# A change to a kernel

A Trainium2 kernel in Tile. Each change is traced through the code before it is run; then its result is given, and at the end why.

## The inputs

The reference program's inputs, by name, type and shape:

~~~text
x: float32 [64, 64, 512]
cond_1024: float32 [64, 256]
L0_cond_W3: float32 [256, 512]
L0_cond_b3: float32 [512]
L0_cond_W2: float32 [512, 512]
L0_cond_b2: float32 [512]
L0_ffn_W_base: float32 [512, 512]
L0_ffn_b_base: float32 [512]
L0_ffn_A_s: float32 [512, 16]
L0_ffn_B_s: float32 [16, 512]
L0_ffn_A_r: float32 [6, 512, 16]
L0_ffn_B_r: float32 [6, 16, 512]
L0_ffn_W_router: float32 [512, 6]
L0_ffn_b_router: float32 [6]
~~~

## The kernel

This version passes the check below.

~~~python
from contextlib import ExitStack
from types import SimpleNamespace
import concourse.bass as bass
import concourse.tile as tile
from concourse import mybir
from concourse.bass import ts
from concourse.masks import make_identity
from concourse._compat import with_exitstack
F32 = mybir.dt.float32
AF = mybir.ActivationFunctionType
ALU = mybir.AluOpType
AX = mybir.AxisListType
PSUM = bass.MemoryType.PSUM
P = 128
B, N, D, Q = 64, 64, 512, 256
E, R, TOP_K = 6, 16, 2
T = B * N
TB = 512
NB = T // (2 * TB)
BB = 2 * TB // N
NH = N // 2
NS = TB // P
NC = D // P
KH = NC // 2
DH = D // 2
NQ = Q // P
CHUNKS = (0, 2, 1, 3)
R2 = TB // 2
G = E + 1
GR = G * R
HC = GR + E
GB = GR + 1
@with_exitstack
def adaln_ffn(ctx: ExitStack, tc: tile.TileContext, xa, x0, x1, head, w3, w2, wb, a, bcat, bb, br, outT):
    nc = tc.nc
    const = ctx.enter_context(tc.tile_pool(name="const", bufs=1))
    xpool = ctx.enter_context(tc.tile_pool(name="x", bufs=3))
    mid = ctx.enter_context(tc.tile_pool(name="mid", bufs=1))
    tmp = ctx.enter_context(tc.tile_pool(name="tmp", bufs=1))
    small = ctx.enter_context(tc.tile_pool(name="small", bufs=1))
    ps_p = ctx.enter_context(tc.tile_pool(name="ps_p", bufs=6, space=PSUM))
    ps_h = ctx.enter_context(tc.tile_pool(name="ps_h", bufs=1, space=PSUM))
    xs, vs, ss = {}, {}, {}
    pair_tags = ("u", "u22", "u21", "u12")
    def temps(name):
        return {n: tmp.tile([P, KH, TB], F32, tag=n, name=f"{n}_{name}") for n in pair_tags}
    def load_x(k):
        xs[k] = xpool.tile([P, NC, 2, TB], F32, tag="x", name=f"x_{k}")
        for c in CHUNKS:
            nc.sync.dma_start(xs[k][:, c].rearrange("p h t -> p (h t)"), x1[k, c])
    def first_rows(c):
        return xs[0][:, c].rearrange("p (g h n) -> p g h n", g=2 if c else 4, h=2)
    def loaded(src, shape, name):
        t = const.tile(shape, F32, tag=name, name=name)
        nc.sync.dma_start(t, src)
        return t
    def load_weight(src, name):
        t = const.tile([P, NC, D], F32, tag=name, name=name)
        for c in range(NC):
            nc.sync.dma_start(t[:, c, :], src[ts(c, P), :])
        return t
    NH0 = NQ * B + 2 * NC
    head_sb = const.tile([P, NH0 + NQ * P], F32, tag="head_sb", name="head_sb")
    cond_sb = head_sb[:, : NQ * B].rearrange("p (c b) -> p c b", c=NQ)
    b3_sb, b2_sb = (head_sb[:, NQ * B + n * NC : NQ * B + (n + 1) * NC] for n in range(2))
    w3_sb = const.tile([P, NC - 1, NQ, P], F32, tag="w3_sb", name="w3_sb")
    w3_of = [head_sb[:, NH0:].rearrange("p (c f) -> p c f", c=NQ)] + [w3_sb[:, f] for f in range(NC - 1)]
    w2_sb = const.tile([P, NC, D], F32, tag="w2_sb", name="w2_sb")
    xs[0] = xpool.tile([P, NC, 2 * TB], F32, tag="x", name="x_0")
    ones = nc.const_aps.tensor(1.0, (P, TB), mybir.dt.bfloat16)
    scratch = const.tile([P, 1], F32, tag="scratch", name="scratch")
    def load_x0(c, g):
        nc.sync.dma_start(xs[0][:, c, ts(g, TB)], x0[2 * c + g - 1])
    def load_xa(n):
        nc.sync.dma_start(xs[0][:, 0, ts(n, TB // 2)], xa[n])
    def load_w2(c):
        nc.sync.dma_start(w2_sb[:, c, :], w2[ts(c, P), :])
    nc.sync.dma_start(head_sb, head)
    nc.scalar.activation(scratch, ones[:, :1], AF.Relu)
    load_xa(0)
    load_w2(0)
    load_xa(1)
    nc.sync.dma_start(w3_sb, w3)
    for c in range(1, NC):
        load_x0(c, 0)
        load_w2(c)
        load_x0(c - 1, 1)
    load_x0(NC - 1, 1)
    a_sb = loaded(a, [P, NC, HC], "a_sb")
    br_sb = loaded(br.partition_broadcast(P), [P, E], "br_sb")
    wb_sb = load_weight(wb, "wb_sb")
    bcat_sb = const.tile([GB, D], F32, tag="bcat_sb", name="bcat_sb")
    nc.sync.dma_start(bcat_sb[:GR], bcat)
    load_x(1)
    nc.sync.dma_start(bcat_sb[GR:], bb)
    ident = const.tile([P, P], F32, tag="ident", name="ident")
    make_identity(nc, ident)
    tri = const.tile([P, E, E], F32, tag="tri", name="tri")
    nc.gpsimd.memset(tri, 0.0)
    for e in range(1, E):
        nc.gpsimd.memset(tri[:, e, :e], 1.0)
    def weight_sums(w, name):
        b11, b12 = w[:, :KH, :DH], w[:, :KH, DH:]
        b21, b22 = w[:, KH:, :DH], w[:, KH:, DH:]
        all_t = const.tile([P, 4, KH, DH], F32, tag=name, name=name)
        t = [all_t[:, i] for i in range(4)]
        steps = [
            lambda: nc.vector.tensor_tensor(t[0], b12, b11, ALU.subtract),
            lambda: nc.vector.tensor_tensor(t[1], b22, t[0], ALU.subtract),
            lambda: nc.vector.tensor_tensor(t[2], b22, b12, ALU.subtract),
            lambda: nc.vector.tensor_tensor(t[3], b21, t[1], ALU.subtract),
        ]
        return {1: b11, 2: b21, 3: b22, 4: t[3], 5: t[0], 6: t[1], 7: t[2], "sums": all_t}, steps
    def inner_weight_side(it, b, engine=nc.vector):
        return [
            lambda: engine.tensor_tensor(it[:, 0], b(0, 1), b(0, 0), ALU.subtract),
            lambda: engine.tensor_tensor(it[:, 1], b(1, 1), it[:, 0], ALU.subtract),
            lambda: engine.tensor_tensor(it[:, 2], b(1, 1), b(0, 1), ALU.subtract),
            lambda: engine.tensor_tensor(it[:, 3], b(1, 0), it[:, 1], ALU.subtract),
        ]
    def inner_weights(w, t, groups):
        low = w.rearrange("p (o k) m -> p o k m", k=KH)
        place, steps = {}, []
        for it, outer, engine in groups:
            if outer == (1, 2):
                b = lambda c, m: low[:, :, c, ts(m, P)]
            elif outer == (3,):
                b = lambda c, m: t[3][:, c, ts(m, P)].unsqueeze(1)
            else:
                step = 3 // (len(outer) - 1)
                b = lambda c, m, step=step: t["sums"][:, ::step, c, ts(m, P)]
            place.update((o, (it, n)) for n, o in enumerate(outer))
            steps.append(inner_weight_side(it, b, engine))
        def side(o, n):
            b = {1: t[o][:, 0, :P], 2: t[o][:, 1, :P], 3: t[o][:, 1, P:]}
            it, i = place[o]
            return b[n] if n in b else it[:, {5: 0, 6: 1, 7: 2, 4: 3}[n], i]
        return side, steps
    def product(ps, i, j, w, s, start=True):
        for c in range(KH):
            nc.tensor.matmul(
                ps, w[i][:, c, ts(j, P)], s[i][:, c, :], start=start and c == 0, stop=c == KH - 1,
                skip_group_check=True,
            )
    q_sb = const.tile([P, NC, B], F32, tag="q_sb", name="q_sb")
    def idle(n):
        p = ps_p.tile([P, TB], F32, tag="pp", name="idle")
        for _ in range(n):
            nc.tensor.matmul(p, ones[:, :P], ones, start=True, stop=True)
    def embed(fs, name):
        pq = ps_h.tile([P, len(fs), B], F32, tag="ph", name=name)
        for n, f in enumerate(fs):
            for c in range(NQ):
                nc.tensor.matmul(
                    pq[:, n], w3_of[f][:, c], cond_sb[:, c, :], start=(c == 0), stop=(c == NQ - 1)
                )
        for n, f in enumerate(fs):
            nc.scalar.activation(q_sb[:, f, :], pq[:, n], AF.Relu, bias=b3_sb[:, f : f + 1])
    def modulate(k):
        vs[k] = v = xs[k]
        vsum = small.tile([P, NC, BB], F32, tag="vsum", name=f"vsum_{k}")
        nq = small.tile([P, NC, BB], F32, tag="nq", name=f"nq_{k}")
        def sums(c, half):
            bs = ts(half, BB // 2)
            xc = v[:, c].rearrange("p h (b n) -> p b h n", n=NH)[:, bs]
            q = q_sb[:, c, ts(k, BB)]
            if half == 0 and c == CHUNKS[0]:
                nc.vector.tensor_scalar(nq, q_sb[:, :, ts(k, BB)], float(N), None, ALU.mult)
            nc.vector.tensor_reduce(vsum[:, c, bs], xc, AX.XY, ALU.add)
            nc.vector.tensor_tensor(vsum[:, c, bs], vsum[:, c, bs], q[:, bs], ALU.mult)
        def batch(c, b):
            x = v[:, c, :, ts(b, NH)]
            nc.scalar.activation(x, x, AF.Identity, bias=vsum[:, c, b : b + 1], scale=nq[:, c, b : b + 1])
        return ({c: [lambda c=c, n=n: sums(c, n) for n in range(2)] for c in CHUNKS},
                {c: [lambda c=c, b=b: batch(c, b) for b in range(BB)] for c in CHUNKS})
    def batches_of(c, lo, hi):
        x = first_rows(c)
        n = BB // x.shape[1]
        x = x[:, lo // n, :, lo % n * NH : (lo % n + hi - lo) * NH]
        return x.rearrange("p h (b n) -> p h b n", n=NH)
    def batch_sums(vsum, c, lo, hi):
        n = min(hi - lo, BB // first_rows(c).shape[1])
        for b in range(lo, hi, n):
            xc = batches_of(c, b, b + n).rearrange("p h b n -> p b h n")
            nc.vector.tensor_reduce(vsum[:, c, b : b + n], xc, AX.XY, ALU.add)
    def modulate_group(v, vsum, c, lo, hi):
        nb = hi - lo
        batch_sums(vsum, c, lo, hi)
        xc = batches_of(c, lo, hi)
        vc = v[:, c, :, lo * NH : hi * NH].rearrange("p h (b n) -> p h b n", n=NH)
        sc = vsum[:, c, lo:hi]
        for h in range(2):
            nc.vector.scalar_tensor_tensor(
                vc[:, h], xc[:, h], float(N), sc.unsqueeze(2).to_broadcast([P, nb, NH]), ALU.mult, ALU.add
            )
        q = q_sb[:, c, lo:hi].unsqueeze(1).unsqueeze(3).to_broadcast([P, 2, nb, NH])
        nc.vector.tensor_tensor(vc, vc, q, ALU.mult)
    def modulate_scalar(v, vsum, nq, c, lo, hi):
        batch_sums(vsum, c, lo, hi)
        nc.vector.tensor_scalar(nq[:, c, lo:hi], q_sb[:, c, lo:hi], float(N), None, ALU.mult)
        nc.vector.tensor_tensor(vsum[:, c, lo:hi], vsum[:, c, lo:hi], q_sb[:, c, lo:hi], ALU.mult)
        for b in range(lo, hi):
            nc.scalar.activation(
                v[:, c, :, ts(b, NH)], batches_of(c, b, b + 1)[:, :, 0], AF.Identity,
                bias=vsum[:, c, b : b + 1], scale=nq[:, c, b : b + 1],
            )
    def row_sums(a, name, cols=slice(0, TB)):
        all_s = mid.tile([P, 4, KH, TB], F32, tag=name, name=name)
        s = [all_s[:, i, :, cols] for i in range(4)]
        a11, a12, a21, a22 = a[:, :KH, 0, cols], a[:, KH:, 0, cols], a[:, :KH, 1, cols], a[:, KH:, 1, cols]
        def steps(c=slice(0, KH), fourth=nc.vector):
            return [
                lambda: nc.vector.tensor_tensor(s[0][:, c], a21[:, c], a22[:, c], ALU.add),
                lambda: nc.vector.tensor_tensor(s[1][:, c], s[0][:, c], a11[:, c], ALU.subtract),
                lambda: nc.vector.tensor_tensor(s[2][:, c], a11[:, c], a21[:, c], ALU.subtract),
                lambda: fourth.tensor_tensor(s[3][:, c], a12[:, c], s[1][:, c], ALU.subtract),
            ]
        return {1: a11, 2: a12, 3: s[3], 4: a22, 5: s[0], 6: s[1], 7: s[2], "sums": all_s}, steps
    behind = []
    def fill(n):
        for _ in range(min(n, len(behind))):
            for step in behind.pop(0):
                step()
    def prepare(k, also=()):
        if k == NB:
            return
        sums, batches = modulate(k)
        made = []
        def row_step(c, n):
            if not made:
                ss[k], row_steps = row_sums(vs[k], "s")
                made.extend(row_steps(slice(c, c + 1)) for c in range(KH))
            made[c][n]()
        early, late = ([lambda c=c, n=n: row_step(c, n) for n in range(4)] for c in range(KH))
        c0, c1, c2, c3 = CHUNKS
        pairs = [batches[c][b : b + 2] for c in CHUNKS for b in range(0, BB, 2)]
        for places, steps in (((4, 4 if k == 1 else 5), sums[c1]), ((16, 16), sums[c2]), ((19, 20), sums[c3]),
                              ((25, 27, 29, 31), early)):
            for n, step in zip(places, steps):
                pairs[n].insert(0, step)
        for n, step in enumerate(also):
            pairs[n if n < 4 else 12 + n].append(step)
        behind.extend([step] for step in sums[c0])
        behind.extend(pairs)
        behind.extend([step] for step in late + prepare_inner(k))
    def inner_row_steps(to, a, engine=nc.vector):
        return [
            lambda: engine.tensor_tensor(to(0), a(0, 1), a(1, 1), ALU.add),
            lambda: engine.tensor_tensor(to(1), to(0), a(0, 0), ALU.subtract),
            lambda: engine.tensor_tensor(to(2), a(0, 0), a(0, 1), ALU.subtract),
            lambda: engine.tensor_tensor(to(3), a(1, 0), to(1), ALU.subtract),
        ]
    def prepare_inner(k):
        s = {}
        def places():
            s["sums"] = mid.tile([P, 4, 4, R2], F32, tag="inner_s", name=f"inner_s_{k}")
            s["first"] = mid.tile([P, 4, 1, R2], F32, tag="inner_s1", name=f"inner_s1_{k}")
        def late_places():
            s["two"] = mid.tile([P, 4, 1, R2], F32, tag="inner_s1", name=f"inner_two_{k}")
            late = mid.tile([P, 4, KH, TB], F32, tag="sy", name=f"inner_late_{k}").rearrange("p n k t -> p (n k t)")
            s["four"] = late[:, : 4 * R2].rearrange("p (n o t) -> p n o t", n=4, o=1)
            s["e3"] = late[:, 4 * R2 : 8 * R2].rearrange("p (j t) -> p j t", j=KH)
        steps = lambda g, a, engine=nc.vector: inner_row_steps(lambda n: s[g][:, n], a, engine)
        of = lambda h: lambda c, r: vs[k][:, KH + c, h, ts(r, R2)].unsqueeze(1)
        where = {1: ("first", 0), 2: ("two", 0), 4: ("four", 0), 5: ("sums", 0), 6: ("sums", 1), 7: ("sums", 2),
                 3: ("sums", 3)}
        def side(o, n):
            a = ss[k][o]
            direct = {1: a[:, 0, :R2], 2: a[:, 1, :R2], 4: a[:, 1, R2:]}
            if n in direct:
                return direct[n]
            g, i = where[o]
            return s[g][:, {5: 0, 6: 1, 7: 2, 3: 3}[n], i]
        inner[k] = dict(s=side, e3=lambda: s["e3"], places=late_places,
                        late=steps("two", of(0), nc.gpsimd) + steps("four", of(1), nc.gpsimd))
        first = steps("first", lambda c, r: vs[k][:, c, 0, ts(r, R2)].unsqueeze(1))
        first.insert(0, places)
        return first + steps("sums", lambda c, r: ss[k]["sums"][:, :, c, ts(r, R2)])
    def relu(y, f, h, src, cols=slice(0, TB)):
        nc.scalar.activation(y[:, f, h, cols], src, AF.Relu, bias=b2_sb[:, f : f + 1])
    def first_mixed(y):
        vs[0] = v = xpool.tile([P, NC, 2, TB], F32, tag="x", name="v_0")
        vsum = small.tile([P, NC, BB], F32, tag="vsum", name="vsum_0")
        nq = small.tile([P, NC, BB], F32, tag="nq", name="nq_0")
        half, cols = BB // 2, BB // 2 * NH
        other = slice(cols, TB)
        s, s_steps = row_sums(v, "s", other)
        def part(p, c, f, lo, hi):
            nc.tensor.matmul(
                p[:, :, lo * NH : hi * NH], w2_sb[:, c, ts(f, P)], v[:, c, :, lo * NH : hi * NH],
                start=(c == 0 and lo == 0), stop=(c == NC - 1), skip_group_check=True,
            )
        def without_sums(c):
            for j in range(KH):
                nc.tensor.matmul(
                    px[:, j], w2_sb[:, c, ts(j, P)], v[:, c, 0, other],
                    start=(c == 0 and j == 0), stop=(c % KH == KH - 1),
                    skip_group_check=True,
                )
        idle(8)
        embed([0], "pq0")
        idle(2)
        p0 = [ps_p.tile([P, 2, cols], F32, tag="pp", name=f"py_{f}") for f in range(NC)]
        px = ps_p.tile([P, KH, cols], F32, tag="pp", name="yx_0")
        p1 = mid.tile([P, 4, 1, R2], F32, tag="inner_s1", name="p1_0").rearrange("p n o t -> p (n o t)")
        p1 = p1[:, : KH * cols].rearrange("p (j t) -> p j t", j=KH)
        for c in range(NC):
            pieces = ((0, half // 2), (half // 2, half)) if c == 0 else ((0, half),)
            for lo, hi in pieces:
                modulate_group(v, vsum, c, lo, hi)
                for f in range(NC):
                    part(p0[f], c, f, lo, hi)
                if c == 0 and lo == 0:
                    embed(range(1, NC), "pq")
            if c > 0:
                modulate_scalar(v, vsum, nq, c - 1, half, BB)
            if c == KH:
                for n in range(KH):
                    without_sums(n)
        nc.scalar.copy(p1, px)
        modulate_scalar(v, vsum, nq, NC - 1, half, BB)
        for f in range(NC):
            nc.scalar.activation(y[:, f, :, :cols], p0[f], AF.Relu, bias=b2_sb[:, f : f + 1])
        for c in range(KH, NC):
            without_sums(c)
        load_x(2)
        for step in t2_steps + inner_steps[:4] + s_steps():
            step()
        prepare(1, tb_steps + inner_steps[4:])
        fill(1)
        pairs = temps(0)
        for j in range(KH):
            relu(y, j, 0, px[:, j], other)
        banks = [ps_p.tile([P, KH, cols], F32, tag="pp", name=f"y{n}_0") for n in "ywz"]
        for j in range(KH):
            f1, f2 = j, KH + j
            temp = lambda n: pairs[n][:, j, :cols]
            py, pw, pz = (p[:, j] for p in banks)
            u, r, r1, r2 = temp("u"), temp("u22"), temp("u21"), temp("u12")
            product(py, 6, j, t2, s, start=j == 0)
            nc.vector.tensor_tensor(u, py, p1[:, j], ALU.add)
            product(pw, 5, j, t2, s, start=j == 0)
            nc.vector.tensor_tensor(r, pw, u, ALU.add)
            product(pz, 7, j, t2, s, start=j == 0)
            nc.vector.tensor_tensor(r, pz, r, ALU.add)
            relu(y, f2, 1, r, other)
            fill(1)
            product(pw, 3, j, t2, s, start=False)
            nc.vector.tensor_tensor(r2, pw, u, ALU.add)
            relu(y, f2, 0, r2, other)
            fill(1)
            product(pz, 4, j, t2, s, start=False)
            nc.vector.tensor_tensor(r1, pz, u, ALU.add)
            relu(y, f1, 1, r1, other)
            fill(1)
    def first_inner(k, y):
        order = (1, 5, 6, 7, 2, 3, 4)
        prepare(k + 1)
        t_side, s_side = inner_t, inner[k]["s"]
        inner[k]["places"]()
        pairs, e3 = temps(k), inner[k]["e3"]()
        p1, p5, u, v7 = (pairs[n] for n in ("u", "u22", "u21", "u12"))
        plus = {1: None, 5: None, 6: p1, 7: u, 2: p1, 3: e3, 4: v7}
        out = {1: p1, 5: p5, 6: u, 7: v7, 2: p1, 3: e3, 4: v7}
        lo, hi = slice(0, TB // 2), slice(TB // 2, TB)
        bank = {}
        add = lambda o, a, b: nc.vector.tensor_tensor(o, a, b, ALU.add)
        def open_banks(t):
            for n in "ab":
                bank[n, t] = ps_p.tile([P, TB], F32, tag="pp", name=f"i{n}_{k}_{t}")
        def q(n, t):
            o = order[t]
            b, cols = {1: ("a", lo), 2: ("a", lo), 5: ("a", hi), 3: ("a", hi), 6: ("b", lo), 7: ("b", hi), 4: ("b", hi)}[n]
            nc.tensor.matmul(
                bank[b, t][:, cols], t_side(o, n), s_side(o, n), start=n == 1, stop=True,
                skip_group_check=True,
            )
        def seed_y(t):
            nc.scalar.copy(bank["b", t][:, lo], bank["a", t][:, lo])
        def seed_z(t):
            nc.scalar.copy(bank["b", t][:, hi], bank["b", t][:, lo])
        def take_w5(t):
            o = order[t]
            r, w5 = out[o][:, 1, hi], bank["a", t][:, hi]
            if plus[o] is None:
                nc.scalar.copy(r, w5)
            else:
                add(r, w5, plus[o][:, 1, hi])
        def take_u(t):
            o = order[t]
            c, y = out[o][:, 1, lo], bank["b", t][:, lo]
            if plus[o] is None:
                nc.scalar.copy(c, y)
            else:
                add(c, y, plus[o][:, 1, lo])
        def take_22(t):
            r = out[order[t]][:, 1, hi]
            add(r, bank["b", t][:, hi], r)
        def take_1(t):
            o = order[t]
            a, c, e = bank["a", t], out[o], plus[o]
            if e is c:
                add(c[:, :, lo], a.rearrange("p (j t) -> p j t", j=KH), c[:, :, lo])
                return
            if e is None:
                nc.scalar.copy(c[:, 0, lo], a[:, lo])
            else:
                add(c[:, 0, lo], a[:, lo], e[:, 0, lo])
            add(c[:, 1, lo], a[:, hi], c[:, 1, lo])
        def take_21(t):
            o = order[t]
            c, z, e = out[o][:, 0, hi], bank["b", t][:, hi], plus[o]
            if e is None:
                nc.scalar.copy(c, z)
            else:
                add(c, z, e[:, 0, hi])
        def relus(c, f, h, cols=slice(0, TB), js=range(KH)):
            for j in js:
                relu(y, f + j, h, c[:, j, cols], cols)
        open_banks(0)
        open_banks(1)
        for t in range(2):
            q(1, t)
            q(5, t)
            seed_y(t)
            take_w5(t)
        q(2, 0)
        q(6, 0)
        take_u(0)
        seed_z(0)
        q(3, 0)
        q(6, 1)
        take_u(1)
        seed_z(1)
        q(7, 0)
        take_22(0)
        q(2, 1)
        for step in inner[k]["late"]:
            step()
        fill(2)
        for t in range(2, 7):
            open_banks(t)
            take_1(t - 2)
            q(1, t)
            q(5, t)
            seed_y(t)
            q(4, t - 2)
            take_21(t - 2)
            q(7, t - 1)
            take_22(t - 1)
            if t > 2:
                take_u(t - 1)
            take_w5(t)
            fill(1)
            q(3, t - 1)
            q(6, t)
            seed_z(t)
            if t > 2:
                q(2, t - 1)
            if order[t - 2] == 6:
                for cols in (hi, lo):
                    nc.gpsimd.tensor_tensor(e3[:, :, cols], u[:, :, cols], p5[:, :, cols], ALU.add)
            if order[t - 2] == 7:
                for cols in (lo, hi):
                    nc.gpsimd.tensor_tensor(p5[:, :, cols], v7[:, :, cols], p5[:, :, cols], ALU.add)
            if order[t - 2] == 2:
                relus(p1, 0, 0)
            fill(2 if t in (4, 5) else 1)
        take_1(5)
        relus(e3, KH, 0, lo)
        q(4, 5)
        take_21(5)
        relus(e3, KH, 0, hi)
        q(7, 6)
        take_22(6)
        take_u(6)
        relus(p5, KH, 1)
        q(3, 6)
        q(2, 6)
        take_1(6)
        relus(v7, 0, 1, lo)
        def rest():
            q(4, 6)
            take_21(6)
            relus(v7, 0, 1, hi)
        return rest
    w = const.tile([P, 2 * NS, G], F32, tag="w", name="w")
    nc.gpsimd.memset(w[:, :, 0:1], 1.0)
    hw = const.tile([P, 2 * NS, GB], F32, tag="hw", name="hw")
    nc.gpsimd.memset(hw[:, :, GR:], 1.0)
    def weigh(k, ph):
        nc.vector.tensor_tensor(
            hw[:, :, :GR].rearrange("p s (g r) -> p s g r", r=R),
            ph[:, :, :GR].rearrange("p s (g r) -> p s g r", r=R),
            w.unsqueeze(3).to_broadcast([P, 2 * NS, G, R]),
            ALU.mult,
        )
    def turn(k):
        pt = ps_h.tile([P, 2 * NS, P], F32, tag="ph", name=f"pt_{k}")
        hwT = small.tile([P, 2, TB], F32, tag="hwT", name=f"hwT_{k}")
        for s in range(2 * NS):
            nc.tensor.transpose(pt[:GB, s, :], hw[:, s, :], ident)
        for h in range(2):
            nc.scalar.copy(hwT[:GB, h], pt[:GB, ts(h, NS)].rearrange("p s t -> p (s t)"))
        return hwT
    def difference(k, hwT):
        hwd = small.tile([P, TB], F32, tag="hwd", name=f"hwd_{k}")
        nc.gpsimd.tensor_tensor(hwd[:GB], hwT[:GB, 0], hwT[:GB, 1], ALU.subtract)
        return hwd
    def gate(k, ph, between=()):
        between = list(between)
        def others():
            if between:
                between.pop(0)()
        shape = [P, 2 * NS, E]
        lg = small.tile(shape, F32, tag="lg", name=f"lg_{k}")
        nc.vector.tensor_tensor(
            lg, ph[:, :, GR:HC], br_sb.unsqueeze(1).to_broadcast(shape), ALU.add
        )
        mx = small.tile([P, 2 * NS], F32, tag="mx", name=f"mx_{k}")
        nc.vector.tensor_reduce(mx, lg, AX.X, ALU.max)
        nc.vector.tensor_tensor(lg, lg, mx.unsqueeze(2).to_broadcast(shape), ALU.subtract)
        g = small.tile(shape, F32, tag="g", name=f"g_{k}")
        nc.scalar.activation(g, lg, AF.Exp)
        others()
        sm = small.tile([P, 2 * NS], F32, tag="sm", name=f"sm_{k}")
        nc.vector.tensor_reduce(sm, g, AX.X, ALU.add)
        rs = small.tile([P, 2 * NS], F32, tag="rs", name=f"rs_{k}")
        nc.vector.reciprocal(rs, sm)
        nc.vector.tensor_tensor(g, g, rs.unsqueeze(2).to_broadcast(shape), ALU.mult)
        pair = [P, 2 * NS, E, E]
        gj = g.unsqueeze(2).to_broadcast(pair)
        ge = g.unsqueeze(3).to_broadcast(pair)
        gt = small.tile(pair, F32, tag="gt", name=f"gt_{k}")
        eq = small.tile(pair, F32, tag="eq", name=f"eq_{k}")
        nc.vector.tensor_tensor(eq, gj, ge, ALU.is_equal)
        others()
        nc.vector.tensor_tensor(gt, gj, ge, ALU.is_gt)
        nc.vector.tensor_tensor(eq, eq, tri.unsqueeze(1).to_broadcast(pair), ALU.mult)
        nc.vector.tensor_tensor(gt, gt, eq, ALU.add)
        others()
        rank = small.tile(shape, F32, tag="rank", name=f"rank_{k}")
        nc.vector.tensor_reduce(rank, gt, AX.X, ALU.add)
        nc.vector.scalar_tensor_tensor(w[:, :, 1:G], rank, float(TOP_K), g, ALU.is_lt, ALU.mult)
    def load_rows(k):
        res = {}
        for n, (f, h) in zip(pair_tags[2:3] + pair_tags[:2] + pair_tags[3:], ((1, 0), (1, 1), (0, 0), (0, 1))):
            res[f, h] = tmp.tile([P, KH, TB], F32, tag=n, name=f"x{n}_{k}")
            nc.sync.dma_start(
                res[f, h], x1[k, f * KH : (f + 1) * KH, :, ts(h, TB)].rearrange("c p t -> p c t")
            )
        return res
    def two_products(k, y, res):
        parts = mid.tile([P, 4, KH, TB], F32, tag="s", name=f"parts_{k}")
        plain = mid.tile([P, 4, 4, R2], F32, tag="inner_s", name=f"inner_y_{k}")
        p1, p2 = parts[:, 0], parts[:, 1]
        operand = {1: y[:, :KH, 0], 2: y[:, KH:, 0]}
        s_side, sums_of = row_places(plain, lambda o: operand[o], {o: (o - 1, (0, 1, 2, 3)) for o in (1, 2)})
        tools = inner_tools(k, "h", (1, 2), low_side, s_side, {1: None, 2: None}, {1: p1, 2: p2})
        for o in (1, 2):
            for step in sums_of(o, lambda c, r, o=o: operand[o][:, c, ts(r, R2)], nc.gpsimd):
                step()
        def first_part():
            tools.open_banks(0)
            tools.q(1, 0)
            tools.q(5, 0)
            tools.seed_y(0)
            tools.take_w5(0)
        def second_part():
            tools.q(6, 0)
            tools.seed_z(0)
            tools.take_u(0)
        def third_part(ph):
            tools.open_banks(1)
            tools.q(1, 1)
            tools.q(5, 1)
            tools.seed_y(1)
            def first():
                tools.q(7, 0)
                tools.q(3, 0)
                tools.q(6, 1)
                tools.seed_z(1)
                tools.q(2, 0)
                tools.take_11(0)
                tools.take_w5(1)
                tools.take_u(1)
                tools.take_22(0)
            gate(k, ph, (first, lambda: tools.take_12(0)))
            tools.q(4, 0)
            tools.take_21(0)
            tools.q(7, 1)
            tools.take_22(1)
            tools.q(3, 1)
            tools.q(2, 1)
        def fourth_part():
            tools.q(4, 1)
            tools.take_21(1)
            tools.add(res[0, 0], res[0, 0], p2, nc.gpsimd)
        return {6: first_part, 7: second_part, "gate": third_part, "end": fourth_part, "p1": p1,
                "one": lambda: tools.take_1(1)}
    def second(k, y, ph, res, two=None):
        sy = sys_[k]
        ps = {}
        def bank(name, j):
            ps[name, j] = ps_p.tile([P, TB], F32, tag="pp", name=f"o{name}_{k}_{j}")
            return ps[name, j]
        def prod(i, j, name, start=True):
            product(bank(name, j) if start else ps[name, j], i, j, tb, sy, start=start)
        def seed(name, source, j):
            nc.scalar.copy(bank(name, j), ps[source, j])
        def row(f, h):
            return res[f // KH, h][:, f % KH]
        def with_x(name, j, f, h):
            t = row(f, h)
            nc.vector.tensor_tensor(t, ps[name, j], t, ALU.add)
            return t
        def routed(name, j, f, hw):
            nc.tensor.matmul(
                ps[name, j], bcat_sb[:, ts(f, P)], hw, start=False, stop=True, skip_group_check=True
            )
        def finish(name, j, f, h):
            nc.sync.dma_start(outT[k, f, h], with_x(name, j, f, h))
        def leave(p, f, h, add):
            nc.vector.tensor_tensor(add, p, add, ALU.add)
            nc.sync.dma_start(outT[k, f, h], add)
        places = list(range(9, 0, -1))
        most = {9: 4, 8: 5, 7: 6}
        def share():
            n = places.pop(0)
            left = len(behind) - 13
            fill(min(left, most.get(n, 6)) if left > 0 else -(-len(behind) // n))
        u12, u22 = {}, {}
        if two:
            copy_in = lambda name, j, source: nc.scalar.copy(bank(name, j), source)
            two["gate"](ph)
            weigh(k, ph)
            two["one"]()
            for j in range(KH):
                copy_in("y", j, two["p1"][:, j])
                prod(6, j, "y", start=False)
            two["end"]()
            for j in range(KH):
                seed("z", "y", j)
                u12[j] = with_x("y", j, KH + j, 0)
                share()
            prod(7, 0, "z", start=False)
            u22[0] = with_x("z", 0, KH, 1)
            hwT = turn(k)
            prod(7, 1, "z", start=False)
            u22[1] = with_x("z", 1, KH + 1, 1)
            for j in range(KH):
                copy_in("x", j, two["p1"][:, j])
        else:
            gate(k, ph)
            prod(1, 0, "x")
            seed("y", "x", 0)
            prod(1, 1, "x")
            seed("y", "x", 1)
            prod(6, 0, "y", start=False)
            seed("z", "y", 0)
            prod(2, 0, "x", start=False)
            weigh(k, ph)
            u12[0] = with_x("y", 0, KH, 0)
            share()
            prod(7, 0, "z", start=False)
            u22[0] = with_x("z", 0, KH, 1)
            prod(6, 1, "y", start=False)
            seed("z", "y", 1)
            u12[1] = with_x("y", 1, KH + 1, 0)
            share()
            prod(2, 1, "x", start=False)
            prod(7, 1, "z", start=False)
            u22[1] = with_x("z", 1, KH + 1, 1)
            hwT = turn(k)
        hwd = difference(k, hwT)
        for step in beside[k]:
            step()
        share()
        prod(4, 0, "z", start=False)
        prod(5, 0, "w")
        share()
        routed("x", 0, 0, hwT[:GB, 0])
        finish("x", 0, 0, 0)
        routed("z", 0, 0, hwT[:GB, 1])
        finish("z", 0, 0, 1)
        routed("w", 0, KH, hwT[:GB, 1])
        leave(ps["w", 0], KH, 1, u22[0])
        share()
        prod(5, 1, "w")
        routed("w", 1, KH + 1, hwT[:GB, 1])
        leave(ps["w", 1], KH + 1, 1, u22[1])
        share()
        routed("x", 1, 1, hwT[:GB, 0])
        finish("x", 1, 1, 0)
        share()
        prod(4, 1, "z", start=False)
        routed("z", 1, 1, hwT[:GB, 1])
        finish("z", 1, 1, 1)
        share()
        prod(3, 0, "w", start=False)
        routed("w", 0, KH, hwd[:GB])
        leave(ps["w", 0], KH, 0, u12[0])
        share()
        prod(3, 1, "w", start=False)
        routed("w", 1, KH + 1, hwd[:GB])
        leave(ps["w", 1], KH + 1, 0, u12[1])
    def inner_tools(k, name, order, t_side, s_side, plus, out, passed_on=lambda t, j, cols: None):
        lo, hi = slice(0, R2), slice(R2, TB)
        bank = {}
        add = lambda o, a, b, engine=nc.vector: engine.tensor_tensor(o, a, b, ALU.add)
        def open_banks(t):
            for n in "ab":
                bank[n, t] = ps_p.tile([P, TB], F32, tag="pp", name=f"{name}{n}_{k}_{t}")
        def accumulate(p, w, s, start=False):
            nc.tensor.matmul(p, w, s, start=start, stop=True, skip_group_check=True)
        def q(n, t):
            o = order[t]
            b, cols = {1: ("a", lo), 2: ("a", lo), 5: ("a", hi), 3: ("a", hi), 6: ("b", lo), 7: ("b", hi), 4: ("b", hi)}[n]
            accumulate(bank[b, t][:, cols], t_side(o, n), s_side(o, n), n == 1)
        def seed_y(t):
            nc.scalar.copy(bank["b", t][:, lo], bank["a", t][:, lo])
        def seed_z(t):
            nc.scalar.copy(bank["b", t][:, hi], bank["b", t][:, lo])
        def take(t, src, at, j, cols):
            c, e = out[order[t]][:, j, cols], plus[order[t]]
            if e is None:
                nc.scalar.copy(c, src[:, at])
            else:
                add(c, src[:, at], e[:, j, cols])
        take_w5 = lambda t: take(t, bank["a", t], hi, 1, hi)
        take_u = lambda t: take(t, bank["b", t], lo, 1, lo)
        def take_22(t):
            r = out[order[t]][:, 1, hi]
            add(r, bank["b", t][:, hi], r)
            passed_on(t, 1, hi)
        def take_11(t):
            take(t, bank["a", t], lo, 0, lo)
        def take_12(t):
            c = out[order[t]][:, 1, lo]
            add(c, bank["a", t][:, hi], c)
        def take_1(t):
            c = out[order[t]]
            if plus[order[t]] is c:
                add(c[:, :, lo], bank["a", t].rearrange("p (j t) -> p j t", j=KH), c[:, :, lo])
            else:
                take_11(t)
                take_12(t)
            passed_on(t, slice(0, KH), lo)
        def take_21(t):
            take(t, bank["b", t], hi, 0, hi)
            passed_on(t, 0, hi)
        return SimpleNamespace(**locals())
    def row_places(tile, operand, place):
        def side(o, n):
            a = operand(o)
            direct = {1: a[:, 0, :R2], 2: a[:, 1, :R2], 4: a[:, 1, R2:]}
            if n in direct:
                return direct[n]
            i, at = place[o]
            return tile[:, at[{5: 0, 6: 1, 7: 2, 3: 3}[n]], i]
        def steps(o, a, engine=nc.vector):
            i, at = place[o]
            return inner_row_steps(lambda n: tile[:, at[n], i], a, engine)
        return side, steps
    def second_inner(k, y, res):
        order = (1, 2, 5, 4, 3)
        lo, hi = slice(0, R2), slice(R2, TB)
        plain = xpool.tile([P, NC, 2, TB], F32, tag="x", name="inner_y").rearrange("p c h t -> p (c h t)")
        plain = plain.rearrange("p (n o t) -> p n o t", n=4, o=4)
        parts = mid.tile([P, 4, KH, TB], F32, tag="s", name=f"parts_{k}")
        p1, p5 = (parts[:, n] for n in range(2))
        x11, x12, x21, x22 = res[0, 0], res[1, 0], res[0, 1], res[1, 1]
        sy, hws = {}, {}
        in_turn = (0, 1, 2, 3)
        s_side, sums_of = row_places(
            plain, lambda o: sy[o], {1: (0, in_turn), 2: (1, in_turn), 5: (1, (3, 1, 2, 0)), 4: (2, in_turn), 3: (3, in_turn)}
        )
        plus = {1: None, 2: x11, 5: None, 4: x21, 3: x12}
        out = {1: p1, 2: x11, 5: p5, 4: x21, 3: x12}
        def passed_on(t, j, cols):
            o = order[t]
            if o == 5:
                add(x12[:, j, cols], x12[:, j, cols], p5[:, j, cols])
                add(x22[:, j, cols], x22[:, j, cols], p5[:, j, cols], nc.gpsimd)
            if o in (5, 4, 3):
                f, h, t = {5: (KH, 1, x22), 4: (0, 1, x21), 3: (KH, 0, x12)}[o]
                j = slice(j, j + 1) if isinstance(j, int) else j
                queue = nc.scalar if o == 3 and cols == hi else nc.sync
                queue.dma_start(
                    outT[k, f + j.start : f + j.stop, h, :, cols].rearrange("f p t -> p f t"), t[:, j, cols]
                )
        tools = inner_tools(k, "j", order, wide["t"], s_side, plus, out, passed_on)
        add, bank, accumulate, open_banks = tools.add, tools.bank, tools.accumulate, tools.open_banks
        q, seed_y, seed_z = tools.q, tools.seed_y, tools.seed_z
        take_w5, take_u, take_22, take_1, take_21 = (
            tools.take_w5, tools.take_u, tools.take_22, tools.take_1, tools.take_21
        )
        def run(steps):
            for step in steps:
                step()
        of_y = lambda f, h: lambda c, r: y[:, f + c, h, ts(r, R2)]
        run(sums_of(1, of_y(0, 0), nc.gpsimd))
        def row_side():
            run(sums_of(2, of_y(KH, 0)))
            got, steps = row_sums(y, "sy")
            sy.update(got)
            steps = steps(fourth=nc.gpsimd)
            run(steps[:3])
            fourth.extend(steps[3:])
        def late_sums():
            of_s = lambda o: lambda c, r: sy[o][:, c, ts(r, R2)]
            run(sums_of(5, of_s(5), nc.gpsimd))
            run(sums_of(4, of_y(KH, 1), nc.gpsimd))
            run(fourth)
            run(sums_of(3, of_s(3), nc.gpsimd))
        fourth = []
        routed_of = {5: ("second", KH), 4: ("second", 0), 3: ("less", KH)}
        def routed(t, n):
            if order[t] not in routed_of:
                return
            name, f = routed_of[order[t]]
            hw = hws[name]
            w = [bcat_sb[:, ts(f + j, P)] for j in range(KH)]
            if n == 1:
                for j, cols in ((1, hi), (0, lo)):
                    accumulate(bank["a", t][:, cols], w[j], hw[:, lo])
            elif n == 22:
                accumulate(bank["b", t][:, hi], w[1], hw[:, hi])
            else:
                accumulate(bank["b", t][:, hi], bcat_d[:, f // KH], hw[:, hi])
        def first_part():
            open_banks(0)
            q(1, 0)
            q(5, 0)
            seed_y(0)
            take_w5(0)
        def second_part():
            q(6, 0)
            seed_z(0)
            take_u(0)
        def leave(f, h, t):
            for j in range(KH):
                nc.sync.dma_start(outT[k, f + j, h], t[:, j])
        def seed(j, name, source):
            bank[name, j] = ps_p.tile([P, TB], F32, tag="pp", name=f"o{name}_{k}_{j}")
            nc.scalar.copy(bank[name, j], source)
        def main_part(ph):
            open_banks(1)
            q(1, 1)
            q(5, 1)
            seed_y(1)
            def first():
                q(7, 0)
                q(3, 0)
                q(6, 1)
                seed_z(1)
                q(2, 0)
                tools.take_11(0)
                take_w5(1)
                take_22(0)
            gate(k, ph, (first, lambda: tools.take_12(0)))
            q(4, 0)
            take_21(0)
            q(7, 1)
            take_22(1)
            take_u(1)
            q(3, 1)
            q(2, 1)
            weigh(k, ph)
            late_sums()
            take_1(1)
            for j in range(KH):
                seed(j, "y", p1[:, j])
                product(bank["y", j], 6, j, tb, sy, start=False)
            q(4, 1)
            take_21(1)
            for j in range(KH):
                seed(j, "z", bank["y", j])
                add(x12[:, j], bank["y", j], x12[:, j])
            product(bank["z", 0], 7, 0, tb, sy, start=False)
            hwT = turn(k)
            hws["second"] = hwT[:GB, 1]
            product(bank["z", 1], 7, 1, tb, sy, start=False)
            for j in range(KH):
                for x in (x21, x22):
                    add(x[:, j], bank["z", j], x[:, j])
            add(x11, x11, p1, nc.gpsimd)
            hws["less"] = difference(k, hwT)[:GB]
            for t in (2, 3):
                open_banks(t)
                q(1, t)
                q(5, t)
                seed_y(t)
                take_w5(t)
            pr = ps_h.tile([P, 2 * NS, P], F32, tag="ph", name=f"pr_{k}")
            pr = pr.rearrange("p (j s) t -> p j (s t)", j=KH)
            for j in range(KH):
                accumulate(pr[:, j], bcat_sb[:, ts(j, P)], hwT[:GB, 0], True)
            add(x11, pr, x11)
            leave(0, 0, x11)
            q(2, 2)
            q(6, 2)
            take_u(2)
            seed_z(2)
            q(3, 2)
            routed(2, 1)
            q(6, 3)
            take_u(3)
            seed_z(3)
            q(7, 2)
            routed(2, 22)
            take_22(2)
            q(2, 3)
            take_1(2)
            open_banks(4)
            q(1, 4)
            q(5, 4)
            seed_y(4)
            q(4, 2)
            routed(2, 4)
            take_21(2)
            q(7, 3)
            routed(3, 22)
            take_22(3)
            take_w5(4)
            q(3, 3)
            q(6, 4)
            seed_z(4)
            routed(3, 1)
            take_1(3)
            q(4, 3)
            routed(3, 4)
            take_21(3)
            q(7, 4)
            routed(4, 22)
            take_22(4)
            take_u(4)
            q(3, 4)
            q(2, 4)
            routed(4, 1)
            take_1(4)
            q(4, 4)
            routed(4, 4)
            take_21(4)
        return {"sums": row_side, 6: first_part, 7: second_part, "all": main_part}
    sys_, inner = {}, {}
    t2, t2_steps = weight_sums(w2_sb, "t2")
    tb, tb_steps = weight_sums(wb_sb, "tb")
    all_t = const.tile([P, 4, 7, P], F32, tag="inner_t", name="inner_t")
    inner_t, inner_steps = inner_weights(
        w2_sb, t2, [(all_t[:, :, a:b], o, nc.vector) for a, b, o in ((0, 4, (5, 6, 7, 4)), (4, 6, (1, 2)), (6, 7, (3,)))]
    )
    inner_steps = sum(inner_steps, [])
    low_t = const.tile([P, 4, 2, P], F32, tag="low_t", name="low_t")
    low_side, low_steps = inner_weights(wb_sb, tb, [(low_t, (1, 2), nc.gpsimd)])
    wide = {}
    bcat_d = const.tile([GB, KH, P], F32, tag="bcat_d", name="bcat_d")
    bcat_pairs = bcat_sb.rearrange("p (f j m) -> p f j m", f=KH, j=KH)
    beside = {
        0: [lambda: nc.gpsimd.tensor_tensor(bcat_d, bcat_pairs[:, :, 0], bcat_pairs[:, :, 1], ALU.subtract)]
        + low_steps[0]
    }
    def wide_sums():
        place = xpool.tile([P, NC, 2, TB], F32, tag="x", name="inner_tb").rearrange("p c h t -> p (c h t)")
        place = place[:, : 12 * P].rearrange("p (n o m) -> p n o m", n=4, o=3)
        high, (beside[1], beside[2]) = inner_weights(
            wb_sb, tb, [(place[:, :, :2], (5, 4), nc.gpsimd), (place[:, :, 2:], (3,), nc.gpsimd)]
        )
        wide["t"] = lambda o, n: (low_side if o in (1, 2) else high)(o, n)
    for k in range(NB):
        y = mid.tile([P, NC, 2, TB], F32, tag="y", name=f"y_{k}")
        rest = None
        if k == 0:
            first_mixed(y)
        else:
            rest = first_inner(k, y)
        if k == 1:
            wide_sums()
        res = load_rows(k)
        if k == 0:
            load_x(3)
        ph = ps_h.tile([P, 2 * NS, P], F32, tag="ph", name=f"ph_{k}")
        groups = [(h, s) for h in range(2) for s in range(NS)]
        if not rest:
            groups.sort(key=lambda g: g[1] // KH)
        two = second_inner(k, y, res) if k == NB - 1 else two_products(k, y, res) if k else None
        for n, (h, s) in enumerate(groups):
            if rest and n == 2:
                rest()
                if "sums" in two:
                    two["sums"]()
            if two and n in two:
                if n == 6:
                    fill(4)
                two[n]()
            for c in range(NC):
                nc.tensor.matmul(
                    ph[:, h * NS + s, :HC], y[:, c, h, ts(s, P)], a_sb[:, c, :],
                    start=(c == 0), stop=(c == NC - 1),
                )
        if k == NB - 1:
            two["all"](ph)
            continue
        sys_[k], steps = row_sums(y, "sy")
        for step in steps():
            step()
        if not two:
            fill(9)
        second(k, y, ph, res, two)
def kernel(**inputs):
    import numpy as np
    import concourse.bacc as bacc
    from concourse.bass_utils import run_bass_kernel_spmd
    i = {n: np.asarray(v) for n, v in inputs.items()}
    chunked = lambda b: b.reshape(NC, P).T
    a = np.concatenate(
        [i["L0_ffn_A_s"], i["L0_ffn_A_r"].transpose(1, 0, 2).reshape(D, E * R), i["L0_ffn_W_router"]], axis=1
    )
    w3 = i["L0_cond_W3"].reshape(NQ, P, NC, P).transpose(1, 2, 0, 3)
    grouped = lambda g: i["x"][:BB].reshape(g, BB // g, 2, NH, D).transpose(4, 0, 2, 1, 3).reshape(NC, P, 2 * TB)
    xa = grouped(4)[0, :, :TB].reshape(P, 2, TB // 2).transpose(1, 0, 2)
    first = np.concatenate([grouped(4)[:1], grouped(2)[1:]])
    plain = i["x"].reshape(NB, BB, 2, NH, D).transpose(4, 0, 2, 1, 3).reshape(D, -1)
    host = {
        "xa": xa,
        "x0": first.reshape(NC, P, 2, TB).transpose(0, 2, 1, 3).reshape(2 * NC, P, TB)[1:],
        "x1": plain.reshape(NC, P, NB, 2 * TB).transpose(2, 0, 1, 3),
        "head": np.concatenate(
            [i["cond_1024"].T.reshape(NQ, P, B).transpose(1, 0, 2).reshape(P, NQ * B)]
            + [chunked(i[n]) for n in ("L0_cond_b3", "L0_cond_b2")]
            + [w3[:, 0].reshape(P, NQ * P)], axis=1
        ),
        "w3": w3[:, 1:],
        "w2": i["L0_cond_W2"],
        "wb": i["L0_ffn_W_base"],
        "a": a.reshape(NC, P, HC).transpose(1, 0, 2),
        "bcat": np.concatenate([i["L0_ffn_B_s"], i["L0_ffn_B_r"].reshape(E * R, D)], axis=0),
        "bb": i["L0_ffn_b_base"].reshape(1, D),
        "br": i["L0_ffn_b_router"],
    }
    nc = bacc.Bacc("TRN2", target_bir_lowering=False, num_devices=1)
    arrays, args = {}, []
    for name, v in host.items():
        v = np.ascontiguousarray(v)
        arrays[f"in_{name}_dram"] = v
        args.append(
            nc.dram_tensor(f"in_{name}_dram", v.shape, mybir.dt.from_np(v.dtype), kind="ExternalInput").ap()
        )
    args.append(nc.dram_tensor("out_dram", (NB, NC, 2, P, TB), F32, kind="ExternalOutput").ap())
    with tile.TileContext(nc) as tc, tc.manual_schedule():
        adaln_ffn(tc, *args)
    r = run_bass_kernel_spmd(nc, [arrays], core_ids=[0])
    out = r.results[0]["out_dram"].reshape(NB, NC, 2, P, BB, NH).transpose(0, 4, 2, 5, 1, 3)
    return np.ascontiguousarray(out).reshape(B, N, D)
~~~

## The check

Each version is built for the chip and then run in the instruction-level simulator with its race detector on. The run must end, and the outputs must be finite and agree with the reference within bounds. A version can fail by a data race, a semaphore race, a deadlock, NaN or inf, wrong values, a read of memory that it has not written, or a refusal by the build. The simulator fills memory that was never written with NaN and refuses most reads of bytes that still belong to an earlier tile. Tile gives a tile its slot at its first write; tiles of one tag take their slots in the order in which the code first writes them, while other ready work may be reordered; a deadlock over slots is found when the kernel is built.

## Change 1, to the kernel above

~~~diff
--- before.py
+++ after.py
@@ -167,7 +167,8 @@
             if half == 0 and c == CHUNKS[0]:
                 nc.vector.tensor_scalar(nq, q_sb[:, :, ts(k, BB)], float(N), None, ALU.mult)
             nc.vector.tensor_reduce(vsum[:, c, bs], xc, AX.XY, ALU.add)
-            nc.vector.tensor_tensor(vsum[:, c, bs], vsum[:, c, bs], q[:, bs], ALU.mult)
+            if half:
+                nc.vector.tensor_tensor(vsum[:, c], vsum[:, c], q, ALU.mult)
         def batch(c, b):
             x = v[:, c, :, ts(b, NH)]
             nc.scalar.activation(x, x, AF.Identity, bias=vsum[:, c, b : b + 1], scale=nq[:, c, b : b + 1])
@@ -583,17 +584,19 @@
                 tools.q(2, 0)
                 tools.take_11(0)
                 tools.take_w5(1)
-                tools.take_u(1)
                 tools.take_22(0)
             gate(k, ph, (first, lambda: tools.take_12(0)))
             tools.q(4, 0)
             tools.take_21(0)
             tools.q(7, 1)
             tools.take_22(1)
+            tools.take_u(1)
             tools.q(3, 1)
             tools.q(2, 1)
-        def fourth_part():
+        def fourth_part(seeds):
+            seeds[0]()
             tools.q(4, 1)
+            seeds[1]()
             tools.take_21(1)
             tools.add(res[0, 0], res[0, 0], p2, nc.gpsimd)
         return {6: first_part, 7: second_part, "gate": third_part, "end": fourth_part, "p1": p1,
@@ -638,18 +641,18 @@
             for j in range(KH):
                 copy_in("y", j, two["p1"][:, j])
                 prod(6, j, "y", start=False)
-            two["end"]()
+            two["end"]([lambda j=j: seed("z", "y", j) for j in range(KH)])
             for j in range(KH):
-                seed("z", "y", j)
                 u12[j] = with_x("y", j, KH + j, 0)
-                share()
+            share()
             prod(7, 0, "z", start=False)
             u22[0] = with_x("z", 0, KH, 1)
             hwT = turn(k)
+            for j in range(KH):
+                copy_in("x", j, two["p1"][:, j])
             prod(7, 1, "z", start=False)
             u22[1] = with_x("z", 1, KH + 1, 1)
-            for j in range(KH):
-                copy_in("x", j, two["p1"][:, j])
+            share()
         else:
             gate(k, ph)
             prod(1, 0, "x")
~~~

### Trace

1. The diff, in order.
   - `sums(c, half)` in `modulate`: the multiply by `q` used to cover `vsum[:, c, bs]` (8 columns) in each half. It now runs only when `half` is 1 and covers `vsum[:, c]` (16 columns). Touches tag "vsum" of pool "small", bufs 1.
   - `third_part`: `tools.take_u(1)` moves from `first` to after `take_22(1)`. Touches PSUM bank b of t=1 and `p2[:, 1, lo]`.
   - `fourth_part(seeds)`: two seed calls are placed around `q(4, 1)`. Touches tag "pp", 6 slots.
   - `second`, branch `two`: both z seeds are passed to `two["end"]`; one `share()` follows the loop instead of two inside it; the x copies move ahead of `prod(7, 1, "z")`; one `share()` closes the branch.

2. Slots for the moved seeds. First writes under "pp" run a0, b0, a1, b1 (tools "h"), then oy0, oy1, oz0, oz1, ox0, ox1, ow0, ow1. With six slots, oz0 takes the slot of a0 and oz1 that of b0. The last reader of a0 is `take_12(0)`, inside `gate`; the last of b0 is `take_21(0)`, inside `third_part`. Both are written before `two["end"]`, so neither seed waits on later code. ox0 takes a1, last read by `two["one"]`. ox1 takes b1, last read by `take_21(1)` in `fourth_part`. Both come before the moved copies.

3. Contents of the seeds. `seed("z", "y", j)` copies `ps["y", j]` after `prod(6, j, "y", start=False)` of the same j, since the y loop precedes `two["end"]`. `with_x("y", j, ...)` only reads that bank. The dictionary entry `ps["z", j]` exists before `prod(7, j, "z", start=False)`. `seeds` has KH = 2 entries, and indices 0 and 1 are used. Values match the old ones.

4. Does the later `take_u(1)` lose its data? It copies bank b1 `lo` into `p2[:, 1, lo]`. After `q(6, 1)` no matmul targets b1 `lo`: `q(7)` and `q(4)` go to `hi` of b, `q(2)` and `q(3)` to bank a. `take_12` for t=1, which adds into `p2[:, 1, lo]`, runs in `two["one"]`, still later. Of the take steps, `take_22(1)` needs only `take_w5(1)`, which stays in `first`. These lines agree.

5. Share counts in the `two` branch. Two calls before, two after; the common part has seven: one after `beside`, one after `prod(5, 0, "w")`, one after the first `leave`, then after the second `leave`, after `finish("x", 1, ...)`, after `finish("z", 1, ...)`, and after the third `leave`. That makes nine, equal to `places` 9..1, so `places.pop(0)` never meets an empty list.

6. Now the `sums` hunk. The new multiply reads columns 0..15 of chunk c when half 1 is executed. It is right only if half 0 of the same chunk has executed already. Which order do the steps have?
   - For c0 = 0: `behind.extend([step] for step in sums[c0])`, giving half 0, then half 1.
   - For the others: `for n, step in zip(places, steps): pairs[n].insert(0, step)`.

7. The lists by hand for k = 1. BB = 1024/64 = 16, so each chunk gives 8 pairs; `pairs` has 32 entries. For c1 = 2 the places are `(4, 4)`.
   - After half 0: `pairs[4] = [h0, batch, batch]`.
   - After half 1: `pairs[4] = [h1, h0, batch, batch]`.
   `insert(0, ...)` twice on one list reverses the two. `fill` runs `for step in behind.pop(0): step()`, front first, so half 1 of chunk 2 executes before half 0.

8. When is that reached? `behind` for k=1 begins with two entries for c0 and then `pairs[0]`, so `pairs[4]` is entry 6. `first_mixed` calls `fill(1)` once after `prepare(1, ...)`, then three times in each of KH = 2 trips: entries 0 through 6. The last `fill(1)` of the j=1 trip pops `pairs[4]`. It is unconditional.

9. Bytes read at that point. `vsum_1` is a new tile [P, 4, 16] in the one slot previously held by `vsum_0`. Its writers so far are `sums(0, 0)`, `sums(0, 1)` (chunk 0, columns 0..15), then the `tensor_reduce` of h1 into `vsum[:, 2, 8:16]`. Next in h1 comes `nc.vector.tensor_tensor(vsum[:, c], vsum[:, c], q, ALU.mult)` with c=2, reading `vsum[:, 2, 0:16]`. Columns 0..7 of chunk 2 have no writer under the name `vsum_1`. Those bytes still hold what `modulate_group` and `modulate_scalar` left in `vsum_0`.

10. Could a reorder put h0 first? The h0 reduce is later in the code and overwrites columns that the h1 multiply reads and writes. Tile's dependency tracking keeps that WAR/WAW pair in written order, and both are on VectorE. Program order therefore stands on every schedule.

11. Was the old form sensitive to the reversal? Old h1 touched only 8..15 and old h0 only 0..7, so the reversed order was harmless. The new form makes them depend on each other.

12. What follows if the read were let through? h0 then writes raw sums into columns 0..7, with no multiply afterwards. `batch` uses `bias=vsum[:, c, b : b + 1]`, so batches 0..7 of chunk 2 would get the sum without the factor q. That is finite and wrong.

13. Other places. `sums[c2]` has `(16, 16)` for every k, also reversed, so chunk 1 repeats the fault. `sums[c3]` at `(19, 20)` and `sums[c1]` at `(4, 5)` for k > 1 keep half 0 first. Shapes in the multiply agree: `vsum[:, c]` and `q` are both [P, 16], all in SBUF, legal for VectorE.

14. Ranking. The PSUM and share changes close. The certain fault is the read in step 9, met during k = 0 while block 1 is being prepared: columns of `vsum_1` not yet written, in a slot that held `vsum_0`. The check refuses such a read, so it precedes the wrong values of step 12. The forecast is a failure on a read of unwritten or foreign bytes, with wrong values as the fallback if that read were tolerated.

Verdict before the run: it reads memory that it has not written, or goes out of bounds (chance of passing: 3 in 100).

### Result

The version read memory that it had not written, or went out of bounds.

~~~text
RuntimeError: Attempt to read data for sbuf tensor vsum_1_290 (id: 33) accessed memory that's potentially conflicting with
  - vsum_0_140 (line 284, id: 28)
~~~

## Trying a fix

Steps 7 and 9 found it: `vsum_1_290` (id 33) is the tile read by half 1's whole-chunk multiply, and `vsum_0_140` (line 284, id 28) still owns columns 0..7. Keeping that multiply requires half 0 first; reversing the insertions cures both `(4, 4)` and `(16, 16)`.

~~~diff
--- before.py
+++ after.py
@@ -238,5 +238,5 @@
         for places, steps in (((4, 4 if k == 1 else 5), sums[c1]), ((16, 16), sums[c2]), ((19, 20), sums[c3]),
                               ((25, 27, 29, 31), early)):
-            for n, step in zip(places, steps):
+            for n, step in reversed(tuple(zip(places, steps))):
                 pairs[n].insert(0, step)
         for n, step in enumerate(also):
~~~

Equal places now yield half 0, half 1, then the batches, so all 16 columns of a chunk are reduced before the multiply and scaled before a batch reads them. Distinct places, and the four early row steps, keep their positions, and the length of `behind` is unchanged. The remaining risk lies in the moved seeds and x copies, where a second fault could have been hidden; their slots and nine share calls check out on paper. Chance of passing: 93 in 100.

The patched version passed the check.

The run confirms that half 0 before half 1 removes the refused read, with every hunk of the change kept. It cures the fault in simulation (the patched version was not run on a chip). One loop also mends chunk 1 at its equal places. No step or wait is added and nothing of the change is given up; only the two halves swap. The moved `take_u(1)`, seeds, x copies and shares passed only together, so no run proves any of them alone.

## Why change 1 failed

The deciding rule comes from the check: most reads of bytes that still belong to an earlier tile are refused, and this one was. The original kernel was protected because each half multiplied only its own `bs` columns, so the reversed order did no harm.

A chip would be harmed (not run): by the code, half 0 later overwrites columns 0..7 with raw sums that nobody multiplies by `q`, so the biases are wrong.

The trace in hindsight. The forecast was right. Steps 7 to 9 decided it: the double `insert(0, ...)`, the unconditional `fill(1)` that reaches the list, and the columns without a writer.

Step 9 has one false detail: the bytes hold "what `modulate_group` and `modulate_scalar` left". Columns 0..7 were written only by `modulate_group`; `modulate_scalar` runs with `half, BB`, columns 8..15.

The slot order of step 2, the later `take_u(1)` of step 4 and the nine shares of step 5 recount correctly; the patched version leaves them unchanged, so its pass agrees with them in the simulator.

To carry over. When a step is widened to use what a sibling step writes, run the queue-building code by hand: two `insert(0, ...)` calls on one list reverse the steps, which was harmless only while they touched disjoint columns.
